# Packed opening loads with a split first transfer, first weight rounding moved to the vector engine, and warm-up from a built-in constant

A Trainium2 kernel in raw Bass, reviewed for correctness before it was run.

## The reference

~~~python
import numpy as np
import jax
import jax.numpy as jnp
def _softmax(x, axis=-1):
    return jax.nn.softmax(x, axis=axis)
def _gelu(x):
    return jax.nn.gelu(x, approximate=True)
def _silu(x):
    return jax.nn.silu(x)
def _sigmoid(x):
    return jax.nn.sigmoid(x)
def _layernorm(x, axis=-1, eps=1e-05):
    m = jnp.mean(x, axis=axis, keepdims=True)
    v = jnp.var(x, axis=axis, keepdims=True)
    return (x - m) / jnp.sqrt(v + eps)
def _scatter_add(tgt, idx, src, axis=0):
    return tgt.at[idx].add(src)
def _segment_sum(src, seg, n):
    return jax.ops.segment_sum(src, seg, n)
kernel_name = 'mk_rec_standalone_d1_rec_r8_2b2dd8'
def setup_inputs(seed: int=0):
    np.random.seed(seed)
    _w = jnp.asarray
    def _rec_inputs():
        import jax
        import jax.numpy as jnp
        _rk = jax.random.key(seed)
        r_features = jax.random.uniform(jax.random.fold_in(_rk, 1), (1024, 2, 5128), jnp.float32, 0.0, 1)
        r_stm = 0.00782532 + 1.00527 * jax.random.normal(jax.random.fold_in(_rk, 2), (1024, 2, 1), jnp.float32)
        return (r_features, r_stm)
    r_features, r_stm = _rec_inputs()
    def _L0_rec_setup():
        import jax, jax.numpy as jnp
        import numpy as np
        B, P, NUM_FEATURES, M = (512, 2, 5128, 512)
        key = jax.random.key(seed)
        ks = jax.random.split(key, 8)
        return {'features': jax.random.uniform(ks[0], (B, P, NUM_FEATURES), dtype=jnp.float32), 'stm': jax.random.normal(ks[1], (B, P, 1), dtype=jnp.float32), 'W_ft': jax.random.normal(ks[2], (M, NUM_FEATURES), dtype=jnp.float32) * 0.01, 'b_ft': jax.random.normal(ks[3], (M,), dtype=jnp.float32) * 0.01, 'W1': jax.random.normal(ks[4], (32, 2 * M), dtype=jnp.float32) * 0.05, 'b1': jax.random.normal(ks[5], (32,), dtype=jnp.float32) * 0.05, 'W2': jax.random.normal(ks[6], (1, 32), dtype=jnp.float32) * 0.1, 'b2': jax.random.normal(ks[7], (1,), dtype=jnp.float32) * 0.1}
    _L0_rec_all = _L0_rec_setup()
    _L0_rec_in = {k: v for k, v in _L0_rec_all.items() if k in ('W_ft', 'b_ft', 'W1', 'b1', 'W2', 'b2')}
    del _L0_rec_all
    return {'r_features': r_features, 'r_stm': r_stm, 'L0_rec_W_ft': _L0_rec_in['W_ft'], 'L0_rec_b_ft': _L0_rec_in['b_ft'], 'L0_rec_W1': _L0_rec_in['W1'], 'L0_rec_b1': _L0_rec_in['b1'], 'L0_rec_W2': _L0_rec_in['W2'], 'L0_rec_b2': _L0_rec_in['b2']}
def reference(r_features, r_stm, L0_rec_W_ft, L0_rec_b_ft, L0_rec_W1, L0_rec_b1, L0_rec_W2, L0_rec_b2):
    import jax
    import jax.numpy as jnp
    def _L0_rec_ref(features, stm, W_ft, b_ft, W1, b1, W2, b2):
        import jax, jax.numpy as jnp
        import numpy as np
        B, P, NUM_FEATURES, M = (512, 2, 5128, 512)
        w = jnp.einsum('bpf,mf->bpm', features, W_ft) + b_ft
        accumulator = stm * w
        l1_x = jnp.clip(accumulator, 0.0, 1.0).reshape(features.shape[0], -1)
        l2_x = jnp.clip(l1_x @ W1.T + b1, 0.0, 1.0)
        return l2_x @ W2.T + b2
    y = _L0_rec_ref(r_features, r_stm, L0_rec_W_ft, L0_rec_b_ft, L0_rec_W1, L0_rec_b1, L0_rec_W2, L0_rec_b2)
    return y
_drawn_inputs = setup_inputs
def setup_inputs(seed=0):
    import zlib
    import numpy as np
    out = dict(_drawn_inputs(seed))
    spreads = {}
    factors = {'L0_rec_b_ft': 2.797}
    for name, (base, spread) in spreads.items():
        noise = np.random.default_rng([zlib.crc32(name.encode()), seed]).standard_normal(out[name].shape)
        drawn = base * np.exp(spread * noise) if base else spread * noise
        out[name] = jnp.asarray(drawn.astype(out[name].dtype))
    for name, factor in factors.items():
        out[name] = (out[name] * factor).astype(out[name].dtype)
    return out
~~~

## The kernel before

This version passed the check below.

~~~python
from contextlib import ExitStack
import concourse.bass as bass
from concourse import mybir
F32 = mybir.dt.float32
F32R = mybir.dt.float32r
ALU = mybir.AluOpType
ACT = mybir.ActivationFunctionType
P = 128
BANK = 512
HALF = 256
WARM_UP = 22
K_PAIRS = 20
COLS = 1024
MH = 256
PASSES = 3
STEPS = PASSES * K_PAIRS + K_PAIRS // 2
STAGED = 4
OPEN = 12
RAW = 6
RAW_HOME = 4
HI = 3
OPEN_HALVES = ((0, 0), (1, 0), (2, 0), (0, 1), (3, 0), (1, 1), (2, 1), (3, 1)) + tuple(
    (g, pos) for g in range(STAGED, OPEN) for pos in range(2))
TURN = 2 * K_PAIRS
LATE_S2 = STAGED
CLOSING = ((0, 0, 0, BANK), (1, 1, 0, BANK), (2, 2, 0, BANK), (3, 3, 0, HALF), (3, 4, HALF, BANK))
HALVES = (((0, 0, 0), (1, 1, 4)), ((1, 1, 0), (0, 0, 4)), ((1, 0, 0), (0, 1, 4)), ((0, 0, 0), (1, 1, 0)))
def pass_of(g):
    f = min(g // K_PAIRS, PASSES)
    return f, g - f * K_PAIRS
def feature_net(nc, x_p, w_p, x_rest, w_rest, stm, b_ft, w1_t, b1, w2_t, b2, out):
    L1 = w1_t.shape[2]
    Q = P // L1
    QB = BANK // Q
    M = 2 * MH
    UT = M // P
    PERSP = COLS // BANK
    KT1 = PERSP * UT
    R = 8
    ctx = ExitStack()
    with ctx:
        base = (nc.sbuf_base + 63) // 64 * 64
        place = [base]
        def sb(name, shape, dt=F32, at=None):
            nbytes = 4
            for n in shape[1:]:
                nbytes *= n
            offset = place[0] if at is None else at
            if at is None:
                place[0] += (nbytes + 63) // 64 * 64
            return nc.alloc_sbuf_tensor_at(name, shape, dt, offset=offset)
        def sem(name):
            return ctx.enter_context(nc.semaphore(name))
        CST = 2 * RAW_HOME
        TST = CST + 4
        KEPT = 2 * RAW
        OUT = TST + 8
        xs_at = place[0]
        xs = sb("xs", [P, TST + K_PAIRS, COLS])
        x_lo = [sb("x_lo_home", [P, CST, COLS], F32R, at=xs_at),
                sb("x_lo_early", [P, 4, COLS], F32R, at=xs_at + 4 * CST * COLS),
                sb("x_lo_late", [P, 4, COLS], F32R, at=xs_at + 4 * TST * COLS)]
        ws_at = place[0]
        ws = sb("ws", [P, KEPT + K_PAIRS, MH])
        w_lo = sb("w_lo", [P, RAW, 2, MH], F32R, at=ws_at)
        x_hi = sb("x_hi", [P, HI, 2, COLS], F32R)
        w_hi = sb("w_hi", [P, HI, 2, MH], F32R)
        c_at = place[0]
        c_early = sb("c_early", [P, 2, 2 * COLS])
        c_late = sb("c_late", [P, 2, 2 * COLS], at=xs_at + 4 * CST * COLS)
        c_all = [c_early[:, 0, :], c_early[:, 1, :], c_late[:, 0, :], c_late[:, 1, :]]
        open_x = sb("open_x", [P, STAGED, COLS], at=c_at)
        xr_raw = sb("xr_raw", [P, 2, COLS], at=c_at)
        wr_raw = sb("wr_raw", [P, 2, MH], at=c_at + 8 * COLS)
        xr_low = sb("xr_low", [P, 2, COLS], F32R, at=c_at)
        wr_low = sb("wr_low", [P, 2, MH], F32R, at=c_at + 8 * COLS)
        xr_at = place[0]
        xr = sb("xr", [P, 2, COLS], F32R)
        open_w = sb("open_w", [P, STAGED, MH], at=xr_at)
        wr = sb("wr", [P, 2, MH], F32R)
        stm_at = xs_at + 4 * (TST + 4) * COLS
        stm_all = sb("stm_all", [P, 2, COLS], at=stm_at)
        hid = sb("hid", [P, 2, QB], at=stm_at + 8 * COLS)
        res = sb("res", [Q, 2, QB], at=stm_at + 9 * COLS)
        b_ft_col = sb("b_ft_col", [P, UT])
        w1_sb = sb("w1_sb", [P, KT1, L1])
        b1_col = sb("b1_col", [P, 1])
        zero = sb("zero", [P, QB])
        w2_diag = sb("w2_diag", [P, Q])
        b2_col = sb("b2_col", [Q, 1])
        idle = sb("idle", [P, BANK // 2], mybir.dt.bfloat16)
        sums = ctx.enter_context(nc.psum_tensor("sums", [P, 8, BANK], F32))
        x_loaded = [sem(f"x_loaded{j}") for j in range(RAW)]
        w_loaded = [sem(f"w_loaded{j}") for j in range(RAW)]
        t_loaded = [sem(f"t_loaded{j}") for j in range(RAW)]
        s_loaded = [sem(f"s_loaded{j}") for j in range(RAW)]
        open_w_loaded = [sem(f"open_w_loaded{j}") for j in range(STAGED)]
        open_x_loaded = [sem(f"open_x_loaded{j}") for j in range(STAGED + 1)]
        open_hi = sem("open_hi")
        open_lo = sem("open_lo")
        a_done = sem("a_done")
        x_sum = sem("x_sum")
        w_sum = sem("w_sum")
        s_kept = sem("s_kept")
        x_hi_ready = sem("x_hi_ready")
        w_hi_ready = sem("w_hi_ready")
        x_lo_ready = sem("x_lo_ready")
        w_lo_ready = sem("w_lo_ready")
        step_done = sem("step_done")
        bank_full = sem("bank_full")
        drained = sem("drained")
        seeded = sem("seeded")
        half_moved = sem("half_moved")
        idle_zeroed = sem("idle_zeroed")
        rest_loaded = sem("rest_loaded")
        rest_hi = sem("rest_hi")
        rest_low = sem("rest_low")
        rest_ready = sem("rest_ready")
        rest_full = sem("rest_full")
        const_zeroed = sem("const_zeroed")
        zero_built = sem("zero_built")
        b_loaded = sem("b_loaded")
        head_loaded = sem("head_loaded")
        stm_loaded = sem("stm_loaded")
        c_sum = sem("c_sum")
        act_ready = sem("act_ready")
        last_sum = sem("last_sum")
        l1_seeded = sem("l1_seeded")
        l1_summed = sem("l1_summed")
        hid_ready = sem("hid_ready")
        l2_full = sem("l2_full")
        res_ready = sem("res_ready")
        stored = sem("stored")
        REST_DMAS = P // (2 * R) + Q
        HEAD_DMAS = 1 + 3 * Q
        def slot(g):
            return g % RAW if g < TURN else (g - TURN) % RAW
        def raw_x(g):
            n = slot(g)
            if n < RAW_HOME:
                return 2 * n
            return (CST if g < TURN else TST) + 2 * (n - RAW_HOME)
        def raw_w(g):
            return 2 * slot(g)
        def x_pair(g):
            f, k = pass_of(g)
            i = raw_x(g)
            j = TST + k if f < 2 else i + 1
            return xs[:, i:j + 1:j - i, :]
        def low_x(g):
            n = slot(g)
            if n < RAW_HOME:
                return x_lo[0][:, 2 * n:2 * n + 2, :]
            n = 2 * (n - RAW_HOME)
            return x_lo[1 if g < TURN else 2][:, n:n + 2, :]
        def w_pair(g):
            f, k = pass_of(g)
            i = raw_w(g)
            j = KEPT + k if f == 1 else i + 1
            return ws[:, i:j + 1:j - i, :]
        def loads_x(g):
            f, _ = pass_of(g)
            return 0 if g < STAGED else 2 if f == PASSES else 1
        def loads_w(g):
            f, _ = pass_of(g)
            return 2 if f == PASSES else 1
        def x_count(g):
            return 16 * sum(loads_x(i) for i in range(g + 1) if slot(i) == slot(g))
        def w_count(g):
            return 16 * sum(loads_w(i) for i in range(g + 1) if slot(i) == slot(g))
        def t_count(k):
            return 16 * (k // RAW + 1)
        def later(g):
            return g - OPEN + 1
        def pieces(g, pos):
            if (g, pos) == (0, 0) or (g < STAGED and pos == 1):
                return (0, BANK), (BANK, COLS)
            return ((0, COLS),)
        def halves_before(n):
            return sum(1 + len(pieces(*half)) for half in OPEN_HALVES[:n])
        def x_sums(g):
            return g + 1 + min(g + 1, STAGED)
        def kept_count(g):
            f, k = pass_of(g)
            if f == 0:
                return max(g + 1 - LATE_S2, 0)
            return K_PAIRS - LATE_S2 + k + 1 if f == 1 and k < LATE_S2 else K_PAIRS
        block = ctx.enter_context(nc.Block())
        @block.sync
        def _(sp):
            sp.dma_start(open_x[:, 0, 0:BANK], x_p[0, :, 0, 0:BANK]).then_inc(open_x_loaded[0], 16)
            sp.dma_start(open_x[:, 0, BANK:COLS], x_p[0, :, 0, BANK:COLS]).then_inc(open_x_loaded[STAGED], 16)
            for g, pos in OPEN_HALVES[1:2 * STAGED]:
                if pos == 0:
                    if g > 1:
                        sp.dma_start(open_w[:, g, :], w_p[g, :, 0, :]).then_inc(open_w_loaded[g], 16)
                    sp.dma_start(open_x[:, g, :], x_p[g, :, 0, :]).then_inc(open_x_loaded[g], 16)
                else:
                    sp.dma_start(ws[:, raw_w(g) + 1, :], w_p[g, :, 1, :]).then_inc(w_loaded[g], 16)
                    sp.dma_start(ws[:, KEPT + g, :], w_p[g, :, 2, :]).then_inc(s_loaded[g], 16)
                    sp.dma_start(xs[:, TST + g, :], x_p[g, :, 1, :]).then_inc(t_loaded[g], 16)
            for g in range(STAGED, STEPS):
                f, k = pass_of(g)
                if g in (TURN + RAW_HOME, TURN + RAW_HOME + 1):
                    sp.wait_ge(x_sum, x_sums(TURN + 2 * (g - TURN - RAW_HOME) + 1))
                elif TURN <= g < TURN + RAW_HOME:
                    sp.wait_ge(step_done, g - RAW_HOME + 1)
                elif g >= RAW:
                    sp.wait_ge(step_done, g - RAW + 1)
                i, j, n = raw_w(g), raw_x(g), slot(g)
                if f == 0:
                    sp.dma_start(ws[:, i:i + 2, :], w_p[k, :, 0:2, :]).then_inc(w_loaded[n], 16)
                    sp.dma_start(ws[:, KEPT + k, :], w_p[k, :, 2, :]).then_inc(s_loaded[n], 16)
                    sp.dma_start(xs[:, j, :], x_p[k, :, 0, :]).then_inc(x_loaded[n], 16)
                    sp.dma_start(xs[:, TST + k, :], x_p[k, :, 1, :]).then_inc(t_loaded[n], 16)
                elif f == 1:
                    sp.dma_start(ws[:, i:i + 2, :], w_p[k, :, 0:2, :]).then_inc(w_loaded[n], 16)
                    sp.dma_start(xs[:, j:j + 2, :], x_p[k, :, 1:3, :]).then_inc(x_loaded[n], 16)
                elif f == 2:
                    sp.dma_start(ws[:, i:i + 2, :], w_p[k, :, 2:4, :]).then_inc(w_loaded[n], 16)
                    sp.dma_start(xs[:, j:j + 2, :], x_p[k, :, 2:4, :]).then_inc(x_loaded[n], 16)
                else:
                    for pos in range(2):
                        sp.dma_start(ws[:, i + pos, :], w_p[2 * k + pos, :, 3, :]).then_inc(w_loaded[n], 16)
                        sp.dma_start(xs[:, j + pos, :], x_p[2 * k + pos, :, 3, :]).then_inc(x_loaded[n], 16)
                if g == TURN + 10:
                    sp.wait_ge(x_sum, x_sums(TURN + 5))
                    sp.dma_start(stm_all[:, :, :].rearrange("p h n -> p (h n)"),
                                 stm.rearrange("(a n) -> a n", a=1).broadcast_to([P, 2 * COLS]))\
                        .then_inc(stm_loaded, 16)
            for n, h in enumerate((1, 0)):
                sp.wait_ge(res_ready, n + 1)
                sp.dma_start(out.rearrange("(h q n) -> h q n", h=2, q=Q)[h], res[:, h, :]).then_inc(stored, 16)
            sp.wait_ge(stored, 32)
        @block.gpsimd
        def _(pool):
            pool.memset(zero[:, :], 0.0).then_inc(zero_built, 1)
            pool.memset(w2_diag[:, :], 0.0).then_inc(const_zeroed, 1)
            pool.wait_ge(step_done, 9)
            pool.dma_start(b_ft_col[:, :], b_ft).then_inc(b_loaded, 16)
            pool.dma_start(xr_raw[:, :, :], x_rest).then_inc(rest_loaded, 16)
            pool.dma_start(wr_raw[:, :, :], w_rest).then_inc(rest_loaded, 16)
            pool.dma_start(w1_sb[:, :, :], w1_t).then_inc(head_loaded, 16)
            pool.wait_ge(const_zeroed, 1)
            for q in range(Q):
                pool.dma_start(b1_col[q * L1:(q + 1) * L1, :], b1).then_inc(head_loaded, 16)
                pool.dma_start(w2_diag[q * L1:(q + 1) * L1, q:q + 1], w2_t).then_inc(head_loaded, 16)
                pool.dma_start(b2_col[q:q + 1, :], b2).then_inc(head_loaded, 16)
            pool.wait_ge(rest_low, 1)
            for q in range(2 * R, P, 4 * R):
                pool.dma_start(wr[q:q + 2 * R, :, :].bitcast(F32), wr_low[q:q + 2 * R, :, :].bitcast(F32))\
                    .then_inc(rest_ready, 16)
            pool.wait_ge(rest_low, 2)
            for q in range(R, P, 2 * R):
                pool.dma_start(xr[q:q + R, :, :].bitcast(F32), xr_low[q:q + R, :, :].bitcast(F32))\
                    .then_inc(rest_ready, 16)
        @block.scalar
        def _(sc):
            def open_half(n, g, pos):
                if g >= HI:
                    sc.wait_ge(step_done if pos else a_done, g - HI + 1)
                if pos == 0 and g < STAGED:
                    sc.wait_ge(open_w_loaded[g], 16)
                    nc.scalar.activation(w_hi[:, g % HI, 0, :], open_w[:, g, :], ACT.Copy).then_inc(open_hi, 1)
                    sc.wait_ge(open_x_loaded[g], 16)
                    for i, (a, b) in enumerate(pieces(g, 0)):
                        if i:
                            sc.wait_ge(open_x_loaded[STAGED], 16)
                        nc.scalar.activation(x_hi[:, g % HI, 0, a:b], open_x[:, g, a:b], ACT.Copy).then_inc(open_hi, 1)
                elif pos == 0:
                    sc.wait_ge(w_loaded[slot(g)], w_count(g))
                    nc.scalar.activation(w_hi[:, g % HI, 0, :], ws[:, raw_w(g), :], ACT.Copy).then_inc(open_hi, 1)
                    sc.wait_ge(x_loaded[slot(g)], x_count(g))
                    nc.scalar.activation(x_hi[:, g % HI, 0, :], xs[:, raw_x(g), :], ACT.Copy).then_inc(open_hi, 1)
                else:
                    sc.wait_ge(w_sum, g + 1)
                    nc.scalar.activation(w_hi[:, g % HI, 1, :], ws[:, raw_w(g) + 1, :], ACT.Copy)\
                        .then_inc(open_hi, 1)
                    parts = pieces(g, 1)
                    for i, (a, b) in enumerate(parts):
                        sc.wait_ge(x_sum, x_sums(g) - len(parts) + i + 1)
                        nc.scalar.activation(x_hi[:, g % HI, 1, a:b], xs[:, TST + g, a:b], ACT.Copy)\
                            .then_inc(open_hi, 1)
            def round_step(g):
                f, k = pass_of(g)
                sc.wait_ge(step_done, g - HI + 1)
                if f < PASSES:
                    sc.wait_ge(w_sum, g + 1)
                    if f == 1 and k < LATE_S2:
                        sc.wait_ge(s_kept, kept_count(g))
                else:
                    sc.wait_ge(w_loaded[slot(g)], w_count(g))
                nc.scalar.activation(w_hi[:, g % HI, :, :], w_pair(g), ACT.Copy).then_inc(w_hi_ready, 1)
                if f < PASSES:
                    sc.wait_ge(x_sum, x_sums(g))
                else:
                    sc.wait_ge(x_loaded[slot(g)], x_count(g))
                nc.scalar.activation(x_hi[:, g % HI, :, :], x_pair(g), ACT.Copy).then_inc(x_hi_ready, 1)
            def seed(b):
                sc.wait_ge(drained, 16 + b + 1)
                nc.scalar.activation(sums[:, b, :], c_all[0][:, b * BANK:(b + 1) * BANK], ACT.Identity,
                                     bias=b_ft_col[:, b // 2:b // 2 + 1]).then_inc(seeded, 1)
            def seed_again(b):
                sc.wait_ge(c_sum, 4)
                sc.wait_ge(drained, 16 + b + 1)
                nc.scalar.activation(sums[:, b, :], c_all[3][:, (b - 4) * BANK:(b - 3) * BANK], ACT.Copy)\
                    .then_inc(seeded, 1)
            def drain(f, banks=range(8)):
                for b in banks:
                    if b < 7:
                        sc.wait_ge(bank_full, 7 * f + b + 1)
                    else:
                        sc.wait_ge(step_done, K_PAIRS * (f + 1))
                    half, n = divmod(b, 4)
                    src = sums[:, b, :]
                    cols = slice(n * BANK, (n + 1) * BANK)
                    if f == 0:
                        nc.scalar.activation(c_all[half][:, cols], src, ACT.Copy).then_inc(drained, 1)
                    elif f == 1:
                        bias = b_ft_col[:, 2 + n // 2:3 + n // 2]
                        if half == 0:
                            nc.scalar.activation(c_all[2][:, cols], src, ACT.Copy).then_inc(drained, 1)
                        else:
                            nc.scalar.activation(c_all[3][:, cols], src, ACT.Identity, bias=bias)\
                                .then_inc(drained, 1)
                    else:
                        m = 2 * half + n // 2
                        to = xs[:, OUT + 2 * half + n // 2, (n % 2) * BANK:(n % 2 + 1) * BANK]
                        nc.scalar.activation(to, src, ACT.Identity, bias=b_ft_col[:, m:m + 1])\
                            .then_inc(drained, 1)
                        if 2 <= b <= 3:
                            seed(b - 2)
                        if b == 3:
                            seed(2)
                            seed(3)
            for g in range(2):
                sc.dma_start(open_w[:, g, :], w_p[g, :, 0, :]).then_inc(open_w_loaded[g], 16)
            for n, (g, pos) in enumerate(OPEN_HALVES):
                open_half(n, g, pos)
            for g in range(OPEN, STEPS):
                if g == 14:
                    sc.wait_ge(rest_loaded, 16 * 2)
                    nc.scalar.activation(wr[:, :, :], wr_raw[:, :, :], ACT.Copy).then_inc(rest_hi, 1)
                if g == 15:
                    nc.scalar.activation(xr[:, :, :], xr_raw[:, :, :], ACT.Copy).then_inc(rest_hi, 1)
                if g == K_PAIRS + 2:
                    sc.wait_ge(rest_ready, 16 * REST_DMAS)
                    drain(0)
                if g == TURN + 2:
                    sc.wait_ge(b_loaded, 16)
                    drain(1)
                if g == 3 * K_PAIRS + 1:
                    drain(2, range(4))
                if g == 3 * K_PAIRS + 2:
                    drain(2, range(4, 8))
                if g == 3 * K_PAIRS + 5:
                    for b in range(4, 8):
                        seed_again(b)
                round_step(g)
            sc.wait_ge(head_loaded, 16 * HEAD_DMAS)
            sc.wait_ge(zero_built, 1)
            sc.wait_ge(c_sum, 14)
            for n in range(2):
                nc.scalar.activation(sums[:, 6 + n, 0:QB], zero[:, :], ACT.Identity,
                                     bias=b1_col[:, 0:1]).then_inc(l1_seeded, 1)
            sc.wait_ge(step_done, STEPS - 2)
            nc.scalar.activation(sums[:, 4, HALF:BANK], sums[:, 3, HALF:BANK], ACT.Copy).then_inc(half_moved, 1)
        @block.vector
        def _(dve):
            def open_low(n, g, pos):
                before = halves_before(n)
                if pos == 0 and g < STAGED:
                    w_src, x_src = open_w[:, g, :], open_x[:, g, :]
                elif pos == 0:
                    w_src, x_src = ws[:, raw_w(g), :], xs[:, raw_x(g), :]
                else:
                    w_src, x_src = ws[:, raw_w(g) + 1, :], xs[:, TST + g, :]
                dve.wait_ge(open_hi, before + 1)
                nc.vector.tensor_tensor(w_lo[:, slot(g), pos, :], w_src, w_hi[:, g % HI, pos, :].bitcast(F32),
                                        ALU.subtract).then_inc(open_lo, 1)
                for i, (a, b) in enumerate(pieces(g, pos)):
                    dve.wait_ge(open_hi, before + 2 + i)
                    nc.vector.tensor_tensor(low_x(g)[:, pos, a:b], x_src[:, a:b],
                                            x_hi[:, g % HI, pos, a:b].bitcast(F32), ALU.subtract)\
                        .then_inc(open_lo, 1)
            def sums_of(g):
                f, k = pass_of(g)
                i, j, n = raw_w(g), raw_x(g), slot(g)
                staged = g < STAGED
                dve.wait_ge(w_loaded[n], w_count(g))
                if f == 0:
                    if staged:
                        dve.wait_ge(open_w_loaded[g], 16)
                    dve.wait_ge(s_loaded[n], t_count(k))
                    nc.vector.tensor_tensor(ws[:, i + 1, :], ws[:, i + 1, :], ws[:, KEPT + k, :], ALU.add)\
                        .then_inc(w_sum, 1)
                    dve.wait_ge(t_loaded[n], t_count(k))
                    if staged:
                        dve.wait_ge(open_x_loaded[g], 16)
                        if g == 0:
                            dve.wait_ge(open_x_loaded[STAGED], 16)
                    else:
                        dve.wait_ge(x_loaded[n], x_count(g))
                    b11 = open_x[:, g, :] if staged else xs[:, j, :]
                    for a, b in pieces(g, 1):
                        nc.vector.tensor_tensor(xs[:, TST + k, a:b], xs[:, TST + k, a:b], b11[:, a:b],
                                                ALU.subtract).then_inc(x_sum, 1)
                    if k >= LATE_S2:
                        dve.wait_ge(w_sum, g + 1)
                        nc.vector.tensor_tensor(ws[:, KEPT + k, :], ws[:, i + 1, :], ws[:, i, :], ALU.subtract)\
                            .then_inc(s_kept, 1)
                elif f == 1:
                    nc.vector.tensor_tensor(ws[:, i, :], ws[:, i, :], ws[:, i + 1, :], ALU.subtract)\
                        .then_inc(w_sum, 1)
                    if k < LATE_S2:
                        dve.wait_ge(w_sum, g + 1)
                        nc.vector.tensor_tensor(ws[:, KEPT + k, :], ws[:, KEPT + k, :], ws[:, i, :], ALU.subtract)\
                            .then_inc(s_kept, 1)
                    dve.wait_ge(x_loaded[n], x_count(g))
                    nc.vector.tensor_tensor(x_pair(g), xs[:, j + 1:j + 2, :].broadcast_to([P, 2, COLS]),
                                            x_pair(g), ALU.subtract).then_inc(x_sum, 1)
                elif f == 2:
                    dve.wait_ge(s_kept, K_PAIRS)
                    nc.vector.tensor_tensor(ws[:, i + 1, :], ws[:, i + 1, :], ws[:, KEPT + k, :], ALU.subtract)\
                        .then_inc(w_sum, 1)
                    dve.wait_ge(x_loaded[n], x_count(g))
                    nc.vector.tensor_tensor(xs[:, j + 1, :], xs[:, j + 1, :], xs[:, TST + k, :], ALU.subtract)\
                        .then_inc(x_sum, 1)
            def low_step(g):
                dve.wait_ge(s_kept, kept_count(g))
                dve.wait_ge(w_hi_ready, later(g))
                nc.vector.tensor_tensor(w_lo[:, slot(g), :, :], w_pair(g),
                                        w_hi[:, g % HI, :, :].bitcast(F32), ALU.subtract).then_inc(w_lo_ready, 1)
                dve.wait_ge(x_hi_ready, later(g))
                nc.vector.tensor_tensor(low_x(g), x_pair(g),
                                        x_hi[:, g % HI, :, :].bitcast(F32), ALU.subtract).then_inc(x_lo_ready, 1)
            def combine(block_, m, other, after):
                cols = slice(m * COLS, (m + 1) * COLS)
                dve.wait_ge(drained, after)
                nc.vector.tensor_tensor(c_all[block_][:, cols], c_all[block_][:, cols], other, ALU.add)\
                    .then_inc(c_sum, 1)
            def scale(block_, h, m, src, summed):
                cols = slice(m * COLS, (m + 1) * COLS)
                dve.wait_ge(stm_loaded, 16)
                dve.wait_ge(c_sum, summed)
                nc.vector.tensor_tensor(c_all[block_][:, cols], src, stm_all[:, h, :], ALU.mult)\
                    .then_inc(c_sum, 1)
            def clip(block_, summed):
                dve.wait_ge(c_sum, summed)
                nc.vector.tensor_scalar(c_all[block_][:, :], c_all[block_][:, :], 0.0, 1.0, ALU.max, ALU.min)\
                    .then_inc(act_ready, 1)
            def hidden(n, h):
                dve.wait_ge(l1_summed, n + 1)
                nc.vector.tensor_scalar(hid[:, h, :], sums[:, 6 + n, 0:QB], 0.0, 1.0,
                                        ALU.max, ALU.min).then_inc(hid_ready, 1)
            def result(n, h):
                dve.wait_ge(head_loaded, 16 * HEAD_DMAS)
                dve.wait_ge(l2_full, n + 1)
                nc.vector.tensor_scalar(res[:, h, :], sums[0:Q, 4 + n, 0:QB],
                                        b2_col[:, 0:1], None, ALU.add).then_inc(res_ready, 1)
            nc.vector.memset(idle[:, :], 0.0).then_inc(idle_zeroed, 1)
            for n, (g, pos) in enumerate(OPEN_HALVES):
                if pos if g < STAGED else not pos:
                    sums_of(g)
                open_low(n, g, pos)
            sums_of(OPEN)
            fourth = PASSES * K_PAIRS
            for g in range(OPEN, STEPS):
                low_first = TURN - 1 <= g < TURN + 3
                if low_first:
                    low_step(g)
                if g + 1 < STEPS:
                    sums_of(g + 1)
                if not low_first:
                    low_step(g)
                if g == 14:
                    dve.wait_ge(rest_hi, 1)
                    nc.vector.tensor_tensor(wr_low[:, :, :], wr_raw[:, :, :], wr[:, :, :].bitcast(F32),
                                            ALU.subtract).then_inc(rest_low, 1)
                if g == 15:
                    dve.wait_ge(rest_hi, 2)
                    nc.vector.tensor_tensor(xr_low[:, :, :], xr_raw[:, :, :], xr[:, :, :].bitcast(F32),
                                            ALU.subtract).then_inc(rest_low, 1)
                for m in range(2):
                    cols = slice(m * COLS, (m + 1) * COLS)
                    if g == TURN + 5 + m:
                        combine(3, m, c_all[2][:, cols], 16)
                    if g == TURN + 8 + m:
                        dve.wait_ge(c_sum, m + 1)
                        combine(3, m, c_all[1][:, cols], 16)
                    if g == fourth:
                        combine(1, m, xs[:, OUT + m, :], 20)
                    if g == fourth + 1:
                        scale(1, 1, m, c_all[1][:, cols], m + 5)
                    if g == fourth + 3:
                        combine(2, m, xs[:, OUT + 2 + m, :], 24)
                    if g == fourth + 4:
                        scale(2, 0, m, c_all[2][:, cols], m + 9)
                if g == fourth + 2:
                    clip(1, 8)
                if g == fourth + 5:
                    clip(2, 12)
                    dve.wait_ge(rest_full, 1)
                    for m in range(2):
                        scale(3, 1, m, sums[:, 4 + 2 * m:6 + 2 * m, :].rearrange("p b n -> p (b n)"), 12)
                if g == fourth + 6:
                    clip(3, 14)
            hidden(0, 1)
            for n, (b, src, lo, hi) in enumerate(CLOSING):
                cols = slice(b * BANK + lo, b * BANK + hi)
                dve.wait_ge(bank_full, 7 * PASSES + n + 1)
                nc.vector.scalar_tensor_tensor(out=c_all[0][:, cols], in0=sums[:, src, lo:hi], scalar=1.0,
                                               in1=stm_all[:, 0, (b % 2) * BANK + lo:(b % 2) * BANK + hi],
                                               op0=ALU.mult, op1=ALU.mult).then_inc(last_sum, 1)
                dve.wait_ge(last_sum, n + 1)
                nc.vector.tensor_scalar(c_all[0][:, cols], c_all[0][:, cols], 0.0, 1.0, ALU.max, ALU.min)\
                    .then_inc(act_ready, 1)
            hidden(1, 0)
            result(0, 1)
            result(1, 0)
        @block.tensor
        def _(pe):
            def product(bank, w, x, m, c, start, stop=False):
                return nc.tensor.matmul(sums[:, bank, :], w[:, m * P:(m + 1) * P], x[:, c * BANK:(c + 1) * BANK],
                                        start=start, stop=stop, skip_group_check=True)
            def operands(g, wpos, xpos):
                return (w_hi[:, g % HI, wpos, :], w_lo[:, slot(g), wpos, :],
                        x_hi[:, g % HI, xpos, :], low_x(g)[:, xpos, :])
            def open_products(n, g, pos):
                before = halves_before(n)
                _, _, bank = HALVES[0][pos]
                wh, wl, xh, xl = operands(g, pos, pos)
                split = len(pieces(g, pos)) > 1
                groups = ((0,), (1,)) if split else ((0, 1),)
                for i, cs in enumerate(groups):
                    pe.wait_ge(open_hi, before + 2 + i)
                    for c in cs:
                        for m in range(2):
                            product(bank + m * 2 + c, wh, xh, m, c, g == 0)
                    pe.wait_ge(open_lo, before + 1)
                    for m in range(2):
                        for c in cs:
                            product(bank + m * 2 + c, wl, xh, m, c, False)
                    pe.wait_ge(open_lo, before + 2 + i)
                    for c in cs:
                        for m in range(2):
                            mm = product(bank + m * 2 + c, wh, xl, m, c, False)
                mm.then_inc(step_done if pos else a_done, 1)
            def step(g):
                f, k = pass_of(g)
                last = g == STEPS - 1 or (f < PASSES and k == K_PAIRS - 1)
                for n, (wpos, xpos, bank) in enumerate(HALVES[f]):
                    wh, wl, xh, xl = operands(g, wpos, xpos)
                    first = k == 0 and (n == 0 or f < PASSES)
                    start = first and (f == 0 or (f == 1 and bank == 4))
                    if n == 0:
                        pe.wait_ge(w_hi_ready, later(g))
                        pe.wait_ge(x_hi_ready, later(g))
                        if last:
                            pe.wait_ge(w_lo_ready, later(g))
                            pe.wait_ge(x_lo_ready, later(g))
                    for m in range(2):
                        for c in range(PERSP):
                            b = bank + m * 2 + c
                            if first:
                                if f < PASSES:
                                    pe.wait_ge(drained, 8 * (f - 1) + b + 1)
                                else:
                                    pe.wait_ge(seeded, b + 1)
                            product(b, wh, xh, m, c, start)
                            if last and f < PASSES:
                                product(b, wh, xl, m, c, False)
                                mm = product(b, wl, xh, m, c, False, stop=True)
                                if not (n == 1 and m == 1 and c == PERSP - 1):
                                    mm.then_inc(bank_full, 1)
                        if last and f < PASSES:
                            continue
                        if n == 0 and m == 0 and not last:
                            pe.wait_ge(w_lo_ready, later(g))
                            pe.wait_ge(x_lo_ready, later(g))
                        for c in range(PERSP):
                            product(bank + m * 2 + c, wh, xl, m, c, False)
                        for c in range(PERSP):
                            mm = product(bank + m * 2 + c, wl, xh, m, c, False)
                mm.then_inc(step_done, 1)
            def closing():
                pe.wait_ge(w_lo_ready, later(STEPS - 1))
                pe.wait_ge(x_lo_ready, later(STEPS - 1))
                for n, (b, dst, lo, hi) in enumerate(CLOSING):
                    m, c = divmod(b, PERSP)
                    if b == 3:
                        pe.wait_ge(half_moved, 1)
                    for g in (STEPS - 2, STEPS - 1):
                        for pos in range(2):
                            wh, wl, xh, xl = operands(g, pos, pos)
                            for w, x in ((wh, xh), (wh, xl), (wl, xh)):
                                mm = nc.tensor.matmul(sums[:, dst, lo:hi], w[:, m * P:(m + 1) * P],
                                                      x[:, c * BANK + lo:c * BANK + hi], start=False,
                                                      stop=g == STEPS - 1 and pos == 1, skip_group_check=True)
                    mm.then_inc(bank_full, 1)
                first_layer(1, 2, 3)
                for n, (b, _, lo, hi) in enumerate(CLOSING):
                    pe.wait_ge(act_ready, 3 + n + 1)
                    mm = first_layer(1, 0, b, lo // QB, hi // QB)
                mm.then_inc(l1_summed, 1)
                second_layer(0, 1)
                second_layer(1, 0)
            def rest_rows(bank, w_block, h):
                for m in range(2):
                    for c in range(PERSP):
                        q = 32 * (m * 2 + c)
                        mm = nc.tensor.matmul(sums[:, bank + m * 2 + c, :],
                                              wr[q:q + 32, w_block, m * P:(m + 1) * P],
                                              xr[q:q + 32, h, c * BANK:(c + 1) * BANK], start=False, stop=False,
                                              skip_group_check=True)
                return mm
            def first_layer(n, block_, b, q_from=0, q_to=Q):
                m, c = divmod(b, PERSP)
                k = c * UT + 2 * (block_ // 2) + m
                for q in range(q_from, q_to):
                    mm = nc.tensor.matmul(sums[q * L1:(q + 1) * L1, 6 + n, 0:QB], w1_sb[:, k, :],
                                          c_all[block_][:, b * BANK + q * QB:b * BANK + (q + 1) * QB],
                                          start=False, stop=b == 3 and block_ in (0, 3),
                                          skip_group_check=True)
                return mm
            def second_layer(n, h):
                pe.wait_ge(hid_ready, n + 1)
                nc.tensor.matmul(sums[0:Q, 4 + n, 0:QB], w2_diag[:, :], hid[:, h, :],
                                 start=True, stop=True).then_inc(l2_full, 1)
            pe.wait_ge(idle_zeroed, 1)
            for _ in range(WARM_UP):
                nc.tensor.matmul(sums[:, 7, 0:BANK // 2], idle[:, 0:P], idle[:, :], start=True, stop=True)
            for n, (g, pos) in enumerate(OPEN_HALVES):
                open_products(n, g, pos)
            for g in range(OPEN, STEPS - 2):
                step(g)
                if g == TURN + 9:
                    pe.wait_ge(rest_ready, 16 * REST_DMAS)
                    rest_rows(0, 0, 1)
                    rest_rows(4, 1, 0)
                if g == PASSES * K_PAIRS + 3:
                    pe.wait_ge(seeded, 8)
                    rest_rows(4, 1, 1).then_inc(rest_full, 1)
                    rest_rows(0, 0, 0)
            pe.wait_ge(head_loaded, 16 * HEAD_DMAS)
            pe.wait_ge(l1_seeded, 2)
            pe.wait_ge(act_ready, 3)
            for b in range(4):
                first_layer(0, 1, b)
            for b in range(4):
                mm = first_layer(0, 3, b)
            mm.then_inc(l1_summed, 1)
            for b in range(3):
                first_layer(1, 2, b)
            closing()
def kernel(**inputs):
    import numpy as np
    import concourse.bacc as bacc
    from concourse.bass_utils import run_bass_kernel_spmd
    arr = {k: np.asarray(v) for k, v in inputs.items()}
    x = arr["r_features"]
    w = arr["L0_rec_W_ft"]
    B, PERSP, F = x.shape
    half = B // 2
    full = 2 * K_PAIRS * P
    x_t = x.reshape(2, half, PERSP, F).transpose(3, 0, 2, 1).reshape(F, 2, PERSP * half)
    x_k = x_t[:full].reshape(K_PAIRS, 2, P, 2, COLS)
    x_p = np.stack([x_k[:, 0, :, 0], x_k[:, 0, :, 1], x_k[:, 1, :, 1], x_k[:, 1, :, 0]], axis=2)
    w_k = w.T[:full].reshape(K_PAIRS, 2, P, 2, MH)
    w_p = np.stack([w_k[:, 0, :, 0], w_k[:, 0, :, 1], w_k[:, 1, :, 1], w_k[:, 1, :, 0]], axis=2)
    rest = F - full
    x_rest = np.ascontiguousarray(np.tile(x_t[full:], (P // rest, 1, 1)))
    w_rest = np.ascontiguousarray(np.tile(w.T[full:].reshape(rest, 2, MH), (P // rest, 1, 1)))
    laid_out = {
        "x_p": np.ascontiguousarray(x_p),
        "w_p": np.ascontiguousarray(w_p),
        "x_rest": x_rest,
        "w_rest": w_rest,
        "stm": np.ascontiguousarray(
            arr["r_stm"].reshape(2, half, PERSP).transpose(0, 2, 1)).reshape(-1),
        "b_ft": np.ascontiguousarray(arr["L0_rec_b_ft"].reshape(-1, 128).T),
        "w1_t": np.ascontiguousarray(arr["L0_rec_W1"].T.reshape(-1, 128, 32).transpose(1, 0, 2)),
        "b1": arr["L0_rec_b1"].reshape(-1, 1),
        "w2_t": np.ascontiguousarray(arr["L0_rec_W2"].T),
        "b2": arr["L0_rec_b2"].reshape(1, 1),
    }
    nc = bacc.Bacc("TRN2", target_bir_lowering=False, num_devices=1, dynamic_dma_scratch_size=4096)
    args = [nc.dram_tensor(k, a.shape, mybir.dt.from_np(a.dtype), kind="ExternalInput").ap()
            for k, a in laid_out.items()]
    out = nc.dram_tensor("out", (B,), F32, kind="ExternalOutput").ap()
    feature_net(nc, *args, out)
    r = run_bass_kernel_spmd(nc, [laid_out], core_ids=[0])
    return r.results[0]["out"].reshape(B, 1)
~~~

## The change

The change shortens the time before the first real matmul. The leading weight and feature blocks of the first four steps are packed into one DRAM array, `o_p`. They land in one buffer, `open_all`, with the first piece split by partition halves over the SP and ACT queues. The vector engine rounds the first weight block while the scalar engine rounds the first features, and step 1's features are handled in two halves. The warm-up matmuls read a framework constant, so they need no memset or wait.

~~~diff
--- before.py
+++ after.py
@@ -7,9 +7,9 @@
 ACT = mybir.ActivationFunctionType
 P = 128
 BANK = 512
 HALF = 256
-WARM_UP = 22
+WARM_UP = 21
 K_PAIRS = 20
 COLS = 1024
 MH = 256
 PASSES = 3
@@ -27,9 +27,9 @@
 HALVES = (((0, 0, 0), (1, 1, 4)), ((1, 1, 0), (0, 0, 4)), ((1, 0, 0), (0, 1, 4)), ((0, 0, 0), (1, 1, 0)))
 def pass_of(g):
     f = min(g // K_PAIRS, PASSES)
     return f, g - f * K_PAIRS
-def feature_net(nc, x_p, w_p, x_rest, w_rest, stm, b_ft, w1_t, b1, w2_t, b2, out):
+def feature_net(nc, o_p, x_p, w_p, x_rest, w_rest, stm, b_ft, w1_t, b1, w2_t, b2, out):
     L1 = w1_t.shape[2]
     Q = P // L1
     QB = BANK // Q
     M = 2 * MH
@@ -68,16 +68,14 @@
         c_at = place[0]
         c_early = sb("c_early", [P, 2, 2 * COLS])
         c_late = sb("c_late", [P, 2, 2 * COLS], at=xs_at + 4 * CST * COLS)
         c_all = [c_early[:, 0, :], c_early[:, 1, :], c_late[:, 0, :], c_late[:, 1, :]]
-        open_x = sb("open_x", [P, STAGED, COLS], at=c_at)
+        open_all = sb("open_all", [P, STAGED * (MH + COLS)], at=c_at)
         xr_raw = sb("xr_raw", [P, 2, COLS], at=c_at)
         wr_raw = sb("wr_raw", [P, 2, MH], at=c_at + 8 * COLS)
         xr_low = sb("xr_low", [P, 2, COLS], F32R, at=c_at)
         wr_low = sb("wr_low", [P, 2, MH], F32R, at=c_at + 8 * COLS)
-        xr_at = place[0]
         xr = sb("xr", [P, 2, COLS], F32R)
-        open_w = sb("open_w", [P, STAGED, MH], at=xr_at)
         wr = sb("wr", [P, 2, MH], F32R)
         stm_at = xs_at + 4 * (TST + 4) * COLS
         stm_all = sb("stm_all", [P, 2, COLS], at=stm_at)
         hid = sb("hid", [P, 2, QB], at=stm_at + 8 * COLS)
@@ -87,16 +85,19 @@
         b1_col = sb("b1_col", [P, 1])
         zero = sb("zero", [P, QB])
         w2_diag = sb("w2_diag", [P, Q])
         b2_col = sb("b2_col", [Q, 1])
-        idle = sb("idle", [P, BANK // 2], mybir.dt.bfloat16)
+        idle = nc.const_aps.tensor(1.0, [P, BANK // 2], mybir.dt.bfloat16)
         sums = ctx.enter_context(nc.psum_tensor("sums", [P, 8, BANK], F32))
         x_loaded = [sem(f"x_loaded{j}") for j in range(RAW)]
         w_loaded = [sem(f"w_loaded{j}") for j in range(RAW)]
         t_loaded = [sem(f"t_loaded{j}") for j in range(RAW)]
         s_loaded = [sem(f"s_loaded{j}") for j in range(RAW)]
-        open_w_loaded = [sem(f"open_w_loaded{j}") for j in range(STAGED)]
-        open_x_loaded = [sem(f"open_x_loaded{j}") for j in range(STAGED + 1)]
+        open_first = sem("open_first")
+        open_x0b_w1 = sem("open_x0b_w1")
+        open_x1b = sem("open_x1b")
+        open_loaded = [sem(f"open_loaded{j}") for j in range(STAGED)]
+        w0_hi = sem("w0_hi")
         open_hi = sem("open_hi")
         open_lo = sem("open_lo")
         a_done = sem("a_done")
         x_sum = sem("x_sum")
@@ -110,9 +111,8 @@
         bank_full = sem("bank_full")
         drained = sem("drained")
         seeded = sem("seeded")
         half_moved = sem("half_moved")
-        idle_zeroed = sem("idle_zeroed")
         rest_loaded = sem("rest_loaded")
         rest_hi = sem("rest_hi")
         rest_low = sem("rest_low")
         rest_ready = sem("rest_ready")
@@ -172,13 +172,23 @@
             return 16 * (k // RAW + 1)
         def later(g):
             return g - OPEN + 1
         def pieces(g, pos):
-            if (g, pos) == (0, 0) or (g < STAGED and pos == 1):
+            if (g, pos) in ((0, 0), (1, 0)) or (g < STAGED and pos == 1):
                 return (0, BANK), (BANK, COLS)
             return ((0, COLS),)
-        def halves_before(n):
+        def lo_before(n):
             return sum(1 + len(pieces(*half)) for half in OPEN_HALVES[:n])
+        def hi_before(n):
+            return lo_before(n) - 1
+        def open_at(g):
+            return g * (MH + COLS)
+        def open_w(g):
+            return open_all[:, open_at(g):open_at(g) + MH]
+        def open_x(g):
+            return open_all[:, open_at(g) + MH:open_at(g + 1)]
+        def load_first(engine, lo, hi):
+            engine.dma_start(open_all[lo:hi, 0:MH + BANK], o_p[lo:hi, 0:MH + BANK]).then_inc(open_first, 16)
         def x_sums(g):
             return g + 1 + min(g + 1, STAGED)
         def kept_count(g):
             f, k = pass_of(g)
@@ -187,15 +197,20 @@
             return K_PAIRS - LATE_S2 + k + 1 if f == 1 and k < LATE_S2 else K_PAIRS
         block = ctx.enter_context(nc.Block())
         @block.sync
         def _(sp):
-            sp.dma_start(open_x[:, 0, 0:BANK], x_p[0, :, 0, 0:BANK]).then_inc(open_x_loaded[0], 16)
-            sp.dma_start(open_x[:, 0, BANK:COLS], x_p[0, :, 0, BANK:COLS]).then_inc(open_x_loaded[STAGED], 16)
+            load_first(sp, 0, P // 2)
+            sp.dma_start(open_all[:, MH + BANK:open_at(1) + MH], o_p[:, MH + BANK:open_at(1) + MH])\
+                .then_inc(open_x0b_w1, 16)
             for g, pos in OPEN_HALVES[1:2 * STAGED]:
                 if pos == 0:
-                    if g > 1:
-                        sp.dma_start(open_w[:, g, :], w_p[g, :, 0, :]).then_inc(open_w_loaded[g], 16)
-                    sp.dma_start(open_x[:, g, :], x_p[g, :, 0, :]).then_inc(open_x_loaded[g], 16)
+                    if g == 1:
+                        a, b = open_at(1) + MH, open_at(1) + MH + BANK
+                        sp.dma_start(open_all[:, a:b], o_p[:, a:b]).then_inc(open_loaded[1], 16)
+                        sp.dma_start(open_all[:, b:open_at(2)], o_p[:, b:open_at(2)]).then_inc(open_x1b, 16)
+                    else:
+                        a, b = open_at(g), open_at(g + 1)
+                        sp.dma_start(open_all[:, a:b], o_p[:, a:b]).then_inc(open_loaded[g], 16)
                 else:
                     sp.dma_start(ws[:, raw_w(g) + 1, :], w_p[g, :, 1, :]).then_inc(w_loaded[g], 16)
                     sp.dma_start(ws[:, KEPT + g, :], w_p[g, :, 2, :]).then_inc(s_loaded[g], 16)
                     sp.dma_start(xs[:, TST + g, :], x_p[g, :, 1, :]).then_inc(t_loaded[g], 16)
@@ -258,16 +273,23 @@
         def _(sc):
             def open_half(n, g, pos):
                 if g >= HI:
                     sc.wait_ge(step_done if pos else a_done, g - HI + 1)
-                if pos == 0 and g < STAGED:
-                    sc.wait_ge(open_w_loaded[g], 16)
-                    nc.scalar.activation(w_hi[:, g % HI, 0, :], open_w[:, g, :], ACT.Copy).then_inc(open_hi, 1)
-                    sc.wait_ge(open_x_loaded[g], 16)
+                if (g, pos) == (0, 0):
+                    sc.wait_ge(open_first, 16 * 2)
+                    for i, (a, b) in enumerate(pieces(0, 0)):
+                        if i:
+                            sc.wait_ge(open_x0b_w1, 16)
+                        nc.scalar.activation(x_hi[:, 0, 0, a:b], open_x(0)[:, a:b], ACT.Copy).then_inc(open_hi, 1)
+                elif pos == 0 and g < STAGED:
+                    if g > 1:
+                        sc.wait_ge(open_loaded[g], 16)
+                    nc.scalar.activation(w_hi[:, g % HI, 0, :], open_w(g), ACT.Copy).then_inc(open_hi, 1)
+                    sc.wait_ge(open_loaded[g], 16)
                     for i, (a, b) in enumerate(pieces(g, 0)):
                         if i:
-                            sc.wait_ge(open_x_loaded[STAGED], 16)
-                        nc.scalar.activation(x_hi[:, g % HI, 0, a:b], open_x[:, g, a:b], ACT.Copy).then_inc(open_hi, 1)
+                            sc.wait_ge(open_x1b, 16)
+                        nc.scalar.activation(x_hi[:, g % HI, 0, a:b], open_x(g)[:, a:b], ACT.Copy).then_inc(open_hi, 1)
                 elif pos == 0:
                     sc.wait_ge(w_loaded[slot(g)], w_count(g))
                     nc.scalar.activation(w_hi[:, g % HI, 0, :], ws[:, raw_w(g), :], ACT.Copy).then_inc(open_hi, 1)
                     sc.wait_ge(x_loaded[slot(g)], x_count(g))
@@ -332,10 +354,9 @@
                             seed(b - 2)
                         if b == 3:
                             seed(2)
                             seed(3)
-            for g in range(2):
-                sc.dma_start(open_w[:, g, :], w_p[g, :, 0, :]).then_inc(open_w_loaded[g], 16)
+            load_first(sc, P // 2, P)
             for n, (g, pos) in enumerate(OPEN_HALVES):
                 open_half(n, g, pos)
             for g in range(OPEN, STEPS):
                 if g == 14:
@@ -367,16 +388,19 @@
             nc.scalar.activation(sums[:, 4, HALF:BANK], sums[:, 3, HALF:BANK], ACT.Copy).then_inc(half_moved, 1)
         @block.vector
         def _(dve):
             def open_low(n, g, pos):
-                before = halves_before(n)
+                before = hi_before(n)
                 if pos == 0 and g < STAGED:
-                    w_src, x_src = open_w[:, g, :], open_x[:, g, :]
+                    w_src, x_src = open_w(g), open_x(g)
                 elif pos == 0:
                     w_src, x_src = ws[:, raw_w(g), :], xs[:, raw_x(g), :]
                 else:
                     w_src, x_src = ws[:, raw_w(g) + 1, :], xs[:, TST + g, :]
-                dve.wait_ge(open_hi, before + 1)
+                if n == 0:
+                    dve.wait_ge(w0_hi, 1)
+                else:
+                    dve.wait_ge(open_hi, before + 1)
                 nc.vector.tensor_tensor(w_lo[:, slot(g), pos, :], w_src, w_hi[:, g % HI, pos, :].bitcast(F32),
                                         ALU.subtract).then_inc(open_lo, 1)
                 for i, (a, b) in enumerate(pieces(g, pos)):
                     dve.wait_ge(open_hi, before + 2 + i)
@@ -388,21 +412,23 @@
                 i, j, n = raw_w(g), raw_x(g), slot(g)
                 staged = g < STAGED
                 dve.wait_ge(w_loaded[n], w_count(g))
                 if f == 0:
-                    if staged:
-                        dve.wait_ge(open_w_loaded[g], 16)
+                    if g == 0:
+                        dve.wait_ge(open_first, 16 * 2)
+                    if staged and g < 2:
+                        dve.wait_ge(open_x0b_w1, 16)
+                    if staged and g > 0:
+                        dve.wait_ge(open_loaded[g], 16)
+                    if g == 1:
+                        dve.wait_ge(open_x1b, 16)
                     dve.wait_ge(s_loaded[n], t_count(k))
                     nc.vector.tensor_tensor(ws[:, i + 1, :], ws[:, i + 1, :], ws[:, KEPT + k, :], ALU.add)\
                         .then_inc(w_sum, 1)
                     dve.wait_ge(t_loaded[n], t_count(k))
-                    if staged:
-                        dve.wait_ge(open_x_loaded[g], 16)
-                        if g == 0:
-                            dve.wait_ge(open_x_loaded[STAGED], 16)
-                    else:
+                    if not staged:
                         dve.wait_ge(x_loaded[n], x_count(g))
-                    b11 = open_x[:, g, :] if staged else xs[:, j, :]
+                    b11 = open_x(g) if staged else xs[:, j, :]
                     for a, b in pieces(g, 1):
                         nc.vector.tensor_tensor(xs[:, TST + k, a:b], xs[:, TST + k, a:b], b11[:, a:b],
                                                 ALU.subtract).then_inc(x_sum, 1)
                     if k >= LATE_S2:
@@ -457,9 +483,10 @@
                 dve.wait_ge(head_loaded, 16 * HEAD_DMAS)
                 dve.wait_ge(l2_full, n + 1)
                 nc.vector.tensor_scalar(res[:, h, :], sums[0:Q, 4 + n, 0:QB],
                                         b2_col[:, 0:1], None, ALU.add).then_inc(res_ready, 1)
-            nc.vector.memset(idle[:, :], 0.0).then_inc(idle_zeroed, 1)
+            dve.wait_ge(open_first, 16 * 2)
+            nc.vector.tensor_copy(w_hi[:, 0, 0, :], open_w(0)).then_inc(w0_hi, 1)
             for n, (g, pos) in enumerate(OPEN_HALVES):
                 if pos if g < STAGED else not pos:
                     sums_of(g)
                 open_low(n, g, pos)
@@ -526,23 +553,25 @@
             def operands(g, wpos, xpos):
                 return (w_hi[:, g % HI, wpos, :], w_lo[:, slot(g), wpos, :],
                         x_hi[:, g % HI, xpos, :], low_x(g)[:, xpos, :])
             def open_products(n, g, pos):
-                before = halves_before(n)
+                hi, lo = hi_before(n), lo_before(n)
                 _, _, bank = HALVES[0][pos]
                 wh, wl, xh, xl = operands(g, pos, pos)
                 split = len(pieces(g, pos)) > 1
                 groups = ((0,), (1,)) if split else ((0, 1),)
                 for i, cs in enumerate(groups):
-                    pe.wait_ge(open_hi, before + 2 + i)
+                    if n == 0:
+                        pe.wait_ge(w0_hi, 1)
+                    pe.wait_ge(open_hi, hi + 2 + i)
                     for c in cs:
                         for m in range(2):
                             product(bank + m * 2 + c, wh, xh, m, c, g == 0)
-                    pe.wait_ge(open_lo, before + 1)
+                    pe.wait_ge(open_lo, lo + 1)
                     for m in range(2):
                         for c in cs:
                             product(bank + m * 2 + c, wl, xh, m, c, False)
-                    pe.wait_ge(open_lo, before + 2 + i)
+                    pe.wait_ge(open_lo, lo + 2 + i)
                     for c in cs:
                         for m in range(2):
                             mm = product(bank + m * 2 + c, wh, xl, m, c, False)
                 mm.then_inc(step_done if pos else a_done, 1)
@@ -626,9 +655,8 @@
             def second_layer(n, h):
                 pe.wait_ge(hid_ready, n + 1)
                 nc.tensor.matmul(sums[0:Q, 4 + n, 0:QB], w2_diag[:, :], hid[:, h, :],
                                  start=True, stop=True).then_inc(l2_full, 1)
-            pe.wait_ge(idle_zeroed, 1)
             for _ in range(WARM_UP):
                 nc.tensor.matmul(sums[:, 7, 0:BANK // 2], idle[:, 0:P], idle[:, :], start=True, stop=True)
             for n, (g, pos) in enumerate(OPEN_HALVES):
                 open_products(n, g, pos)
@@ -670,9 +698,11 @@
     w_p = np.stack([w_k[:, 0, :, 0], w_k[:, 0, :, 1], w_k[:, 1, :, 1], w_k[:, 1, :, 0]], axis=2)
     rest = F - full
     x_rest = np.ascontiguousarray(np.tile(x_t[full:], (P // rest, 1, 1)))
     w_rest = np.ascontiguousarray(np.tile(w.T[full:].reshape(rest, 2, MH), (P // rest, 1, 1)))
+    o_p = np.concatenate([part for g in range(STAGED) for part in (w_p[g, :, 0], x_p[g, :, 0])], axis=1)
     laid_out = {
+        "o_p": np.ascontiguousarray(o_p),
         "x_p": np.ascontiguousarray(x_p),
         "w_p": np.ascontiguousarray(w_p),
         "x_rest": x_rest,
         "w_rest": w_rest,
~~~

## The check

The check is the build for the chip, then a run in the instruction-level simulator with its race detector on. The run must end, and the outputs must be finite and agree with the reference within bounds. The ways it can end:

A. it passes
B. a data race: two accesses to the same memory (SBUF, PSUM or DRAM) that nothing orders, a PSUM bank conflict among them
C. a semaphore race: a wait that different increments can meet, or an increment or clear that is not ordered with a wait and can change what the wait sees
D. deadlock or hang: instructions wait on each other for ever, whether the build finds the cycle, the simulator stops, or the run times out
E. NaN or inf turns up in an output or on the way
F. wrong values: finite, but they differ from the reference by more than the check allows
G. a read of memory that was never written or still holds another tile's data, or an access out of bounds
H. the build refuses the kernel: no space, an operand or instruction that the hardware rules do not allow, or a check of the builder such as low-precision accumulation
I. the chip stops the program with an error

## The review, before the run

**Layout.** `open_all` holds 4 × 1280 = 5120 floats from `c_at`. `c_early` covers the first 4096, so the last 1024, which are exactly `open_x(3)`, lie over `xr[:, 0, :]`. The old `open_w` occupied those same bytes.
- `xr` is first written by ACT at `g == 15`. By then ACT has waited on `x_sum` past step 3 and on `step_done`, so every DVE read of `open_x(3)` is finished.
- `xr_raw` and `wr_raw` cover floats 0..2560, which are steps 0 and 1. Pool writes them after `pool.wait_ge(step_done, 9)`. PE reaches that count only after the `open_hi` and `open_lo` counts of all four staged steps.
- `c_early` is drained into much later.

**Host packing.** `o_p` concatenates `w_p[g, :, 0]` (128×256) and `x_p[g, :, 0]` (128×1024) on axis 1. This matches `open_at(g) = g * (MH + COLS)`. `o_p` is first both in `laid_out` and in the signature.

**Load coverage.**
- Columns 0..768 arrive in two partition halves, 32 counts on `open_first`. Every wait asks for `16 * 2`, so neither half can meet it alone.
- Columns 768..1536 (the second half of x0, and w1) are on `open_x0b_w1`.
- Columns 1536..2048 are on `open_loaded[1]`, and 2048..2560 on `open_x1b`.
- Steps 2 and 3 are whole, on `open_loaded[g]`. `open_loaded[0]` is never used or waited on.

ACT skips the wait for w1 (`if g > 1`), but it already waited on `open_x0b_w1` in half (0,0). `sums_of` waits on every piece it reads.

**`open_hi` counts.** Half (0,0) now gives 2 increments instead of 3.
- `hi_before(0)` is -1, so its x waits are 1 and 2, and its weight wait is replaced by `w0_hi`.
- `hi_before(1) = 2`: w at 3, x at 4 and 5. ACT increments exactly those.
- `hi_before(2) = 5`: 6 and 7. `hi_before(3) = 7`. Later halves add the same amount to both counters.

**`open_lo` counts.** Half (0,0) takes 1, 2, 3, and half (1,0) takes 4, 5, 6. PE waits for 4 then 5, and 4 then 6, in its two groups. The new split of (1,0) comes from `pieces`, which ACT, DVE and PE all use. `x_sums` depends only on `pieces(g, 1)`, which is unchanged.

**`w_hi[:, 0, 0, :]`.** The DVE `tensor_copy` writes it. DVE waits on its own `w0_hi` before subtracting, and PE waits on `w0_hi` before its first product. ACT overwrites the slot at (3,0) after `a_done >= 1`. PE reaches that count only after consuming both the high and low parts.

**Deadlock.** The new DVE wait depends only on two DMAs issued at the head of SP and ACT. PE half (0,0) needs ACT and DVE work with no back edge. The (3,0) wait on `a_done` is unchanged.

**Numerics.** The copy writes an F32R tile from F32. The low part is computed from what was actually written, so the split stays consistent whichever engine rounds. DVE already writes F32R tiles in `w_lo`.

**Warm-up.** Bank 7 now receives 128.0 instead of 0. The first real product there has `start` true (`g == 0`) and overwrites it. Under the Trainium skill's "PSUM — Partial Sum Buffer", a first matmul clears the bank's written bits and then overwrites, so nothing leaks into the sums. No other engine touches bank 7 then.

**Least trusted place:** `idle = nc.const_aps.tensor(1.0, [P, BANK // 2], mybir.dt.bfloat16)`. It needs bf16 1.0 to be a constant set up before the block, ordered ahead of PE, and accepted as a step-0 matmul operand. Placement starts at `nc.sbuf_base`, so a constant set up beforehand is not overlapped. The skill's "TensorE: Matmul & The Clock Gate" gives a fast weight load column step range that includes 0. A framework constant has to be ready before any engine's body starts. What remains is a small build risk or an unordered read.

Removed names (`halves_before`, `open_x_loaded`, `open_w_loaded`, `idle_zeroed`, `xr_at`) have no remaining uses. The semaphore total falls by two.

Chances: A 88%, B 4%, C 1%, D 1%, E 0.5%, F 1.5%, G 1%, H 2.5%, I 0.5%.

Forecast: A

## The result

The version passed the check. It also gave the right result on a Trainium2 chip.

## Why

No run with a part left out is shown, so the explanation rests on the code and on the passing run of this version. The slips named below were not run.

**Shifted `open_hi` count.** ACT no longer rounds the first weight block, so half (0,0) gives 2 increments of `open_hi` in place of 3. Its `open_lo` count stays at 3. The line `return lo_before(n) - 1` applies that shift to every later half, and DVE and PE both use it.
- The first three halves give ACT 2 + 3 + 2 = 7 increments. DVE's `open_low` for (2,0) waits for 6 and then 7, which fits.
- With the old count the last wait there would be 8. The eighth increment is ACT's weight rounding for (0,1), which stands behind `sc.wait_ge(w_sum, g + 1)`.
- DVE issues that `w_sum` in `sums_of(0)`, which its code places after `open_low` for (2,0). DVE would then wait at (2,0) for ACT, and ACT at (0,1) for DVE: a deadlock.

**First weight block.** `w_hi[:, 0, 0, :]` is now written by DVE.
- `open_hi` no longer covers this write, so `pe.wait_ge(w0_hi, 1)` is what orders PE's first product after the copy. Without it that product would race with the copy.
- DVE's own subtraction waits on `dve.wait_ge(w0_hi, 1)`.
- ACT writes the same place again at (3,0), after `a_done` reaches 1. PE gives that count after it has used both the high and the low part.

**Shared `open_first`.** Two DMAs from two queues each add 16. All three waits, one in ACT and two in DVE, ask for `16 * 2`, so neither half of the partitions can satisfy them alone. A wait for 16 could have passed with half of the tile missing.

**Skipped wait for step 1's weights.** ACT omits the wait when `g` is 1. The transfer on `open_x0b_w1` runs to `open_at(1) + MH`, so it includes that block, and ACT waited on it in half (0,0). A transfer cut at `open_at(1)` would have left the read uncovered.

**Reused bytes.** `open_x(3)` covers floats 4096 to 5120 of `open_all`, which are the bytes of `xr[:, 0, :]`. ACT writes `xr` only at `g == 15` of its main loop, after earlier `step_done` waits that follow the opening reads. `xr_raw` and `wr_raw` cover floats 0 to 2560, and Pool loads them after `pool.wait_ge(step_done, 9)`.

**Warm-up sums.** Ones in place of zeros leave 128 in columns 0 to 255 of bank 7. The first real product there comes at (0,1) with `start` true, since `g == 0`, and overwrites them. Without that flag 128 would have been added to real sums.

**Rounding.** The low part is the source minus the high part that was actually written. The pair therefore stays consistent whether DVE or ACT rounds.

**Not settled.** The inside of `nc.const_aps` is not printed. The call stands after `nc.sbuf_base` was read and the SBUF buffers were placed. The pass is consistent with a constant that is already filled and clear of those buffers, but no line shows it. Whether DVE and ACT round to the same bits, and whether the opening became faster, is not shown either.

## On a chip

A simulator pass leaves open the real arrival of the two half transfers that share `open_first`: the Trainium skill's "DMA: Bandwidth & Descriptors" says that partial semaphore counts do not tell which bytes have landed, and the code waits for the full 32. Here the chip gave the right result, which supports that order without proving it for every timing; no chip time is shown.

## The review in hindsight

The forecast was right. The deciding step was the recount of both semaphores half by half, in particular "`hi_before(0)` is -1, so its x waits are 1 and 2, and its weight wait is replaced by `w0_hi`", together with the check that PE also waits on `w0_hi`.

The weak point is the constant. "A framework constant has to be ready before any engine's body starts" was asserted with no line behind it. The remark on fast weight load shows only that a column step of 0 lies in the range for that mode. It does not show that the operand has such a step or that the build accepts it. "Placement starts at `nc.sbuf_base`" is true, but the constant is requested after placement, so it does not by itself exclude an overlap. The review did name this place as least trusted and left some chance for it, and the result is consistent with the assumption.

## What to carry to other kernels

When one producer in a counted chain moves to another engine, recount its old semaphore for every consumer, and give the moved write its own wait in each engine that reads it. When one semaphore collects several DMAs in flight together, wait for their full sum. When a transfer is cut at a new place, match every reader's columns to the transfer that carries them. When a warm-up leaves nonzero data in PSUM, check that the first real matmul in that bank starts a new accumulation.
